# A change to a kernel

A Trainium2 kernel in Tile for eight cores. Each change is traced through the code before it is run; then its result is given, and at the end why.

## The inputs

From the reference program:

~~~python
kernel_name = 'mk_flamingo_gated_d1_seqx_r8_8afc83'
~~~

The reference program's inputs, by name, type and shape, before any split over the cores:

~~~text
x: bfloat16 [32, 56, 128]
ctx_1024: bfloat16 [32, 1500, 128]
g_xattn: bfloat16 [1]
g_ffn: bfloat16 [1]
L0_xattn_Wq: bfloat16 [128, 128]
L0_xattn_bq: bfloat16 [128]
L0_xattn_Wk: bfloat16 [128, 128]
L0_xattn_bk: bfloat16 [128]
L0_xattn_Wv: bfloat16 [128, 128]
L0_xattn_bv: bfloat16 [128]
L0_xattn_Wo: bfloat16 [128, 128]
L0_xattn_bo: bfloat16 [128]
L0_ffn_router_w: bfloat16 [160, 128]
L0_ffn_expert_bias: bfloat16 [160]
L0_ffn_w_gate: bfloat16 [160, 64, 128]
L0_ffn_w_down: bfloat16 [160, 128, 64]
L0_ffn_w_gate_shared: bfloat16 [64, 128]
L0_ffn_w_down_shared: bfloat16 [128, 64]
~~~

## The kernel

This version passes the check below.

~~~python
import numpy as np
import ml_dtypes
import concourse.tile as tile
from concourse import mybir, bass
BF = mybir.dt.bfloat16
F32 = mybir.dt.float32
AF = mybir.ActivationFunctionType
ALU = mybir.AluOpType
NB, T, C, D, H = 4, 56, 1500, 128, 16
KC, CW = 12, 125
HT = 112
NA, NBT = 168, 56
GROUPS = ((112, 0), (56, 112), (56, 168))
NE, NI = 160, 64
NJ = 80
def input_shard_spec():
    c = ("core_a", "core_b", "hbm")
    return {"x": (c, None, None), "ctx_1024": (c, None, None)}
def _consts():
    cb = np.zeros((128, 128 + 2 * T), np.float32)
    cb[:, :128] = np.eye(128)
    for s in range(2):
        for r in range(128):
            if s == 0 or r >= 32:
                cb[r, 128 + s * T + (s * 96 + r) % T] = 1.0
    cf = np.zeros((128, 8 + 64), np.float32)
    for p in range(128):
        cf[p, (p % 64) // 8] = 1.0 / np.sqrt(8.0)
        for s in range(2):
            h = (s * 96 + p) // T
            cf[p, 8 + s * 32 + h * 8:8 + s * 32 + h * 8 + 8] = 1.0
    return cb.astype(ml_dtypes.bfloat16), cf
def kernel(tc, ins, outs):
    nc = tc.nc
    cbn, cfn = _consts()
    cb_d = nc.inline_tensor(cbn, name="cst_bf")
    cf_d = nc.inline_tensor(cfn, name="cst_f32")
    with tc.sbuf_pool(name="sb", bufs=1) as sb, \
            tc.sbuf_pool(name="wk", bufs=2) as wk, \
            tc.tile_pool(name="dr", bufs=1, space=bass.MemoryType.DRAM) as dr, \
            tc.psum_pool(name="ps", bufs=3) as ps, \
            tc.psum_pool(name="ps1", bufs=1) as ps1:
        cst = sb.tile([128, 128 + 2 * T], BF, name="cst")
        cstf = sb.tile([128, 72], F32, name="cstf")
        ident = cst[:, 0:128]
        xs = sb.tile([HT, 2, D], BF, name="xs")
        xq = sb.tile([T, 2, D], BF, name="xq")
        wkT = sb.tile([128, 128], BF, name="wkT")
        wkn = sb.tile([128, 128], BF, name="wkn")
        kT = sb.tile([128, C + 3], BF, name="kT")
        QT = sb.tile([128, NB, H * T], BF, name="QT")
        wqT = sb.tile([128, 128], BF, name="wqT")
        wvT = sb.tile([128, 128], BF, name="wvT")
        woT = sb.tile([128, 128], BF, name="woT")
        ctxT = sb.tile([128, NB * C + 16], BF, name="ctxT")
        bqc = sb.tile([128, 1], BF, name="bqc")
        bvc = sb.tile([128, 1], BF, name="bvc")
        mhalf = sb.tile([128, 1], F32, name="mhalf")
        nc.vector.memset(mhalf[:], -0.5)
        zz = sb.tile([128, 512], BF, name="zz")
        nc.vector.memset(zz[:], 0.0)
        warm = sb.tile([128, 1], F32, name="warm")
        nc.scalar.activation(warm[:], mhalf[:], AF.Exp)
        nc.scalar.dma_start(out=xs[:], in_=ins["x"].rearrange("b t d -> (b t) d").rearrange("(h p) d -> p h d", p=HT))
        nc.gpsimd.dma_start(out=cst[:], in_=cb_d[:, :])
        cf = ins["ctx_1024"].rearrange("b c d -> (b c) d")
        rwT = sb.tile([128, NE], BF, name="rwT")
        wgsT = sb.tile([128, NI], BF, name="wgsT")
        wdsn = sb.tile([128, NI], BF, name="wdsn")
        wdsT = sb.tile([NI, 128], BF, name="wdsT")
        wgT = sb.tile([128, NE * NI], BF, name="wgT")
        wdn = sb.tile([128, NE, NI], BF, name="wdn")
        wdT = sb.tile([128, NJ, 128], BF, name="wdT")
        wg = ins["L0_ffn_w_gate"].rearrange("e i h -> (e i) h")
        wd = ins["L0_ffn_w_down"].rearrange("e h i -> h e i")
        def load_ctx(a, b):
            nc.sync.dma_start_transpose(out=ctxT[:, a:b], in_=cf[a:b, :])
        def load_wd(j):
            nc.sync.dma_start(out=wdn[:, j * 40:(j + 1) * 40, :], in_=wd[:, j * 40:(j + 1) * 40, :])
        load_ctx(0, 512)
        nc.sync.dma_start_transpose(out=wkT[:], in_=ins["L0_xattn_Wk"][:, :])
        nc.sync.dma_start_transpose(out=wqT[:], in_=ins["L0_xattn_Wq"][:, :])
        nc.gpsimd.dma_start(out=cstf[:], in_=cf_d[:, :])
        nc.gpsimd.dma_start(out=bqc[:], in_=ins["L0_xattn_bq"].rearrange("(p o) -> p o", o=1))
        load_ctx(512, 1504)
        nc.sync.dma_start_transpose(out=wvT[:], in_=ins["L0_xattn_Wv"][:, :])
        load_ctx(1504, 3008)
        load_wd(0)
        load_ctx(3008, 4512)
        load_wd(1)
        load_ctx(4512, 6000)
        load_wd(2)
        nc.sync.dma_start_transpose(out=woT[:], in_=ins["L0_xattn_Wo"][:, :])
        nc.sync.dma_start_transpose(out=rwT[:], in_=ins["L0_ffn_router_w"][:, :])
        nc.sync.dma_start_transpose(out=wgsT[:], in_=ins["L0_ffn_w_gate_shared"][:, :])
        nc.sync.dma_start(out=wdsn[:], in_=ins["L0_ffn_w_down_shared"][:, :])
        load_wd(3)
        for j in range(4):
            nc.sync.dma_start_transpose(out=wgT[:, j * 2560:(j + 1) * 2560], in_=wg[j * 2560:(j + 1) * 2560, :])
        for j in range(4):
            nc.sync.dma_start_transpose(out=wdT[:, j * 20:(j + 1) * 20, :],
                                        in_=wdn[:, j * 40:(j + 1) * 40, :].rearrange("h e i -> h (e i)"))
        V = sb.tile([CW, NB * KC, 4, 33], BF, name="V")
        nc.vector.memset(V[:, :, :, 32:33], 1.0)
        tg = sb.tile([128, 2], F32, name="tg")
        last = {}
        def layernorm(src, dst, n=HT):
            st = wk.tile([HT, 6], F32, name="st")
            mv = wk.tile([HT, 2], F32, name="mv")
            rs = wk.tile([HT, 1], F32, name="rs")
            nc.vector.bn_stats(out=st[0:n], in_=src)
            nc.vector.bn_aggr(out=mv[0:n], in_=st[0:n])
            nc.vector.tensor_scalar(rs[0:n], mv[0:n, 1:2], 1e-5, None, ALU.add)
            last["pow"] = nc.gpsimd.tensor_tensor(rs[0:n], rs[0:n], mhalf[0:n, :], ALU.pow)
            nc.vector.tensor_scalar(dst, src, mv[0:n, 0:1], rs[0:n], ALU.subtract, ALU.mult)
        xn1 = sb.tile([HT, 2, D], BF, name="xn1")
        xnT1 = sb.tile([128, 2, HT], BF, name="xnT1")
        qm = sb.tile([128, NB, 8 * T], BF, name="qm")
        def qt_norm(h):
            layernorm(xs[:, h, :], xn1[:, h, :])
        def qt_trans(h):
            p = ps1.tile([128, HT], BF, name="mt", tag="m")
            nc.tensor.transpose(p[:], xn1[:, h, :], ident[0:HT, 0:HT])
            nc.vector.tensor_copy(xnT1[:, h, :], p[:])
        def qt_proj(h):
            pq = ps1.tile([128, HT], F32, name="pq", tag="m")
            nc.tensor.matmul(pq[:], lhsT=wqT[:], rhs=xnT1[:, h, :], start=True, stop=True)
            for i in range(2):
                nc.vector.scalar_tensor_tensor(
                    qm[:, 2 * h + i, :].rearrange("p (j t) -> p j t", j=8),
                    pq[:, i * T:(i + 1) * T].unsqueeze(1).to_broadcast([128, 8, T]), bqc[:],
                    cstf[:, 0:8].unsqueeze(2).to_broadcast([128, 8, T]), ALU.add, ALU.mult)
        qt_norm(0)
        qt_norm(1)
        nc.gpsimd.dma_start(out=wkn[:], in_=ins["L0_xattn_Wk"][:, :])
        nc.gpsimd.dma_start(out=xq[:], in_=ins["x"].rearrange("b t d -> t b d")[:, 2:4, :])
        nc.gpsimd.dma_start(out=bvc[:], in_=ins["L0_xattn_bv"].rearrange("(p o) -> p o", o=1))
        rows = sb.tile([1, 128 + NE], BF, name="rows")
        nc.gpsimd.dma_start(out=rows[:, 0:128], in_=ins["L0_xattn_bo"].rearrange("(o p) -> o p", o=1))
        nc.gpsimd.dma_start(out=rows[:, 128:128 + NE], in_=ins["L0_ffn_expert_bias"].rearrange("(o p) -> o p", o=1))
        gg = sb.tile([128, 2], BF, name="gg")
        nc.gpsimd.dma_start(out=gg[:, 0:1], in_=ins["g_xattn"][:].partition_broadcast(128))
        nc.gpsimd.dma_start(out=gg[:, 1:2], in_=ins["g_ffn"][:].partition_broadcast(128))
        ones = sb.tile([1, 128], BF, name="ones")
        nc.gpsimd.memset(ones[:], 1.0)
        nc.gpsimd.memset(ctxT[:, NB * C:], 0.0)
        def make_k(n):
            lo, hi = (500 * n + 3 if n else 0), 500 * n + 503
            w = hi - lo
            if n:
                p = ps1.tile([128, 512], F32, name="pk", tag="m")
                nc.tensor.matmul(p[:, 0:w], lhsT=wkT[:], rhs=ctxT[:, lo:hi], start=True, stop=True)
                nc.vector.tensor_copy(kT[:, lo:hi], p[:, 0:w])
            else:
                p = ps.tile([128, 2, 512], F32, name="S", tag="S")
                nc.tensor.matmul(p[:, 0, 0:w], lhsT=wkT[:], rhs=ctxT[:, lo:hi], start=True, stop=True)
                nc.scalar.copy(kT[:, 0:256], p[:, 0, 0:256])
                nc.scalar.copy(kT[:, 256:w], p[:, 0, 256:w])
        def make_v(b, g):
            p = ps1.tile([128, 4, 128], F32, name="pv", tag="m")
            for i in range(4):
                c0 = b * C + (g * 4 + i) * CW
                nc.tensor.matmul(p[:, i, :], lhsT=ctxT[:, c0:c0 + 128], rhs=wvT[:], start=(i == 0), stop=True,
                                 skip_group_check=True)
            k0 = b * KC + g * 4
            nc.vector.tensor_copy(V[:, k0:k0 + 4, :, 0:32],
                                  p[0:CW, :, :].rearrange("p k (g j) -> p k g j", g=4))
        Ss, Es, Os = {}, {}, {}
        def make_q(b):
            p = ps.tile([128, 2, 512], F32, name="S", tag="S")
            for a in range(2):
                r = slice(64 * a, 64 * a + 64)
                nc.tensor.matmul(p[:, a, 0:448], lhsT=wkn[r, :], rhs=qm[r, b, :], start=True, stop=True)
            nc.vector.tensor_copy(QT[:, b, :].rearrange("p (a c) -> p a c", a=2), p[:, :, 0:448])
        def score(b, k):
            p = ps.tile([128, 2, 512], F32, name="S", tag="S")
            c0 = b * C + k * CW
            for a in range(2):
                if b == 0:
                    r = slice(64 * a, 64 * a + 64)
                    nc.tensor.matmul(p[:, a, 0:448], lhsT=kT[r, c0:c0 + 128], rhs=qm[r, 0, :], start=True, stop=True)
                else:
                    nc.tensor.matmul(p[:, a, 0:448], lhsT=ctxT[:, c0:c0 + 128],
                                     rhs=QT[:, b, a * 448:(a + 1) * 448], start=True, stop=True)
            Ss[b, k] = p
        def expo(b, k):
            e = wk.tile([128, H * T], BF, name="E", bufs=4)
            p = Ss.pop((b, k))
            nc.scalar.activation(e[0:CW, :].rearrange("p (a c) -> p a c", a=2), p[0:CW, :, 0:448], AF.Exp)
            Es[b, k] = e
        def av(b, k):
            if k == 0:
                Os[b] = ps1.tile([128, 8, 33], F32, name="O", tag="O")
            o, e = Os[b], Es.pop((b, k))
            for g in range(4):
                for s in range(2):
                    c0 = g * 224 + s * 96
                    nc.tensor.matmul(o[:, g * 2 + s, :], lhsT=e[0:CW, c0:c0 + 128], rhs=V[:, b * KC + k, g, :],
                                     start=(k == 0 and g == 0 and s == 0), stop=(k == KC - 1), skip_group_check=True)
        aT = sb.tile([128, NB * T], BF, name="aT")
        den = sb.tile([128, NB, 8], F32, name="den")
        oms = {}
        def finish(b):
            o = Os.pop(b)
            om = wk.tile([128, 2, 4, 32], BF, name="om")
            tmp = wk.tile([128, 4, 2, 32], F32, name="tmp")
            rec = wk.tile([128, 8], F32, name="rec")
            nc.vector.tensor_copy(den[:, b, :], o[:, :, 32])
            nc.vector.reciprocal(rec[:], den[:, b, :])
            o4 = o[:].rearrange("p (g s) j -> p g s j", s=2)
            msk = cstf[:, 8:72].rearrange("p (s j) -> p s j", s=2).unsqueeze(1).to_broadcast([128, 4, 2, 32])
            nc.vector.tensor_tensor(tmp[:], o4[:, :, :, 0:32], msk, ALU.mult)
            nc.vector.tensor_tensor(om[:].rearrange("p s g j -> p g s j"), tmp[:],
                                    rec[:].rearrange("p (g s) -> p g s", s=2).unsqueeze(3).to_broadcast([128, 4, 2, 32]),
                                    ALU.mult)
            oms[b] = om
        def finish2(b):
            om = oms.pop(b)
            pa = ps1.tile([128, T], F32, name="pa", tag="m")
            for s in range(2):
                nc.tensor.matmul(pa[:], lhsT=om[:, s, :, :].rearrange("p g j -> p (g j)"),
                                 rhs=cst[:, 128 + s * T:128 + (s + 1) * T], start=(s == 0), stop=(s == 1))
            nc.vector.tensor_scalar(aT[:, b * T:(b + 1) * T], pa[:], bvc[:], None, ALU.add)
        x2 = sb.tile([HT, 3, D], F32, name="x2")
        xT2 = sb.tile([128, 2, NB * T], BF, name="xT2")
        cbt = [sb.tile([128, NJ, n], BF, name=f"cbt{g}") for g, (n, _) in enumerate(GROUPS)]
        def boundary(g):
            n, t0 = GROUPS[g]
            xin = xs[:, 0, :] if g == 0 else xq[:, g - 1, :]
            py = ps1.tile([HT, 128], F32, name="py", tag="m")
            nc.tensor.matmul(py[0:n, :], lhsT=aT[:, t0:t0 + n], rhs=woT[:], start=True, stop=False)
            nc.tensor.matmul(py[0:n, :], lhsT=ones[:, 0:n], rhs=rows[:, 0:128], start=False, stop=True)
            nc.vector.scalar_tensor_tensor(x2[0:n, g, :], py[0:n, :], tg[0:n, 0:1], xin, ALU.mult, ALU.add)
            xn = wk.tile([HT, D], F32, name="xn")
            hl = wk.tile([HT, 2, D], BF, name="hl")
            layernorm(x2[0:n, g, :], xn[0:n, :], n)
            nc.vector.tensor_copy(hl[0:n, 0, :], xn[0:n, :])
            nc.vector.tensor_tensor(hl[0:n, 1, :], xn[0:n, :], hl[0:n, 0, :], ALU.subtract)
            yield
            pt = ps1.tile([128, 2, HT], BF, name="pt", tag="m")
            for i in range(2):
                nc.tensor.transpose(pt[:, i, 0:n], hl[0:n, i, :], ident[0:n, 0:n])
            nc.vector.tensor_copy(xT2[:, :, t0:t0 + n], pt[:, :, 0:n])
            yield
            pr = ps1.tile([HT, NE], F32, name="pr", tag="m")
            nc.tensor.matmul(pr[0:n, :], lhsT=xT2[:, 0, t0:t0 + n], rhs=rwT[:], start=True, stop=False)
            nc.tensor.matmul(pr[0:n, :], lhsT=xT2[:, 1, t0:t0 + n], rhs=rwT[:], start=False, stop=False)
            nc.tensor.matmul(pr[0:n, :], lhsT=ones[:, 0:n], rhs=rows[:, 128:128 + NE], start=False, stop=True)
            yield
            pb = wk.tile([HT, NE], F32, name="pb")
            nc.scalar.activation(pb[0:n], pr[0:n, :], AF.Tanh, scale=0.5)
            nc.vector.tensor_scalar(pb[0:n], pb[0:n], 1.0, 0.5, ALU.add, ALU.mult)
            m8 = wk.tile([HT, 8], F32, name="m8")
            nc.vector.max(out=m8[0:n], in_=pb[0:n])
            rest = wk.tile([HT, NE], F32, name="rest")
            nc.vector.match_replace(out=rest[0:n], in_to_replace=m8[0:n], in_values=pb[0:n], imm_value=0.0)
            sm = wk.tile([HT, 1], F32, name="sm")
            nc.vector.reduce_sum(out=sm[0:n], in_=m8[0:n], axis=mybir.AxisListType.X)
            nc.vector.tensor_scalar(sm[0:n], sm[0:n], 1e-9, None, ALU.add)
            rw = wk.tile([HT, 1], F32, name="rw")
            nc.vector.reciprocal(rw[0:n], sm[0:n])
            nc.vector.tensor_tensor(rest[0:n], pb[0:n], rest[0:n], ALU.subtract)
            cm = wk.tile([HT, NE], BF, name="cm")
            nc.vector.tensor_scalar(cm[0:n], rest[0:n], rw[0:n], 2.5, ALU.mult, ALU.mult)
            yield
            pc = ps1.tile([128, 2, HT], BF, name="pc", tag="m")
            nc.tensor.transpose(pc[:, 0, 0:n], cm[0:n, 0:128], ident[0:n, 0:n])
            nc.tensor.transpose(pc[0:32, 1, 0:n], cm[0:n, 128:160], ident[0:n, 0:n])
            ct = wk.tile([128, 2, HT], BF, name="ct")
            nc.vector.tensor_copy(ct[:, 0, 0:n], pc[:, 0, 0:n])
            nc.vector.tensor_copy(ct[0:32, 1, 0:n], pc[0:32, 1, 0:n])
            cd = dr.tile([2, NJ, n], BF, name=f"cd{g}")
            cde = cd[:].rearrange("a j t -> j a t")
            nc.sync.dma_start(out=cde[0:64], in_=ct[:, 0, 0:n])
            nc.sync.dma_start(out=cde[64:80], in_=ct[0:32, 1, 0:n])
            for q in range(2):
                for e in range(2):
                    nc.sync.dma_start(out=cbt[g][64 * e:64 * e + 64, q * 40:(q + 1) * 40, :],
                                                  in_=cd[:][e, q * 40:(q + 1) * 40, :].partition_broadcast(64))
            yield
        h1 = [sb.tile([128, NJ * NA], BF, name="h1a"), sb.tile([128, NJ * NBT], BF, name="h1b")]
        hs = sb.tile([NI, NB * T], BF, name="hs")
        xo = sb.tile([HT, 3, D], BF, name="xo")
        PARTS = ((NA, 0, 3), (NBT, 168, 8))
        units_of = [[(u, min(u + 2 * cpb, NJ)) for u in range(0, NJ, 2 * cpb)] for _, _, cpb in PARTS]
        Gs = {}
        def gate(h, u):
            n, t0, cpb = PARTS[h]
            ja, jb = units_of[h][u]
            p = ps.tile([128, 2, 512], F32, name="S", tag="S")
            for j in range(ja, jb):
                i = j - ja
                nc.tensor.matmul(p[:, i // cpb, (i % cpb) * n:(i % cpb + 1) * n], lhsT=wgT[:, j * 128:(j + 1) * 128],
                                 rhs=xT2[:, 0, t0:t0 + n], start=(i % cpb == 0), stop=True, skip_group_check=True)
            Gs[h, u] = p
        def gate_act(h, u):
            n, t0, cpb = PARTS[h]
            ja, jb = units_of[h][u]
            p = Gs.pop((h, u))
            hv = h1[h][:, ja * n:jb * n]
            if jb - ja > cpb:
                nc.scalar.activation(hv.rearrange("p (a c) -> p a c", a=2), p[:, :, 0:cpb * n], AF.Silu)
            else:
                nc.scalar.activation(hv, p[:, 0, 0:(jb - ja) * n], AF.Silu)
            if h == 0:
                hv3 = hv.rearrange("p (j t) -> p j t", t=n)
                nc.vector.tensor_tensor(hv3[:, :, 0:112], hv3[:, :, 0:112], cbt[0][:, ja:jb, :], ALU.mult)
                nc.vector.tensor_tensor(hv3[:, :, 112:168], hv3[:, :, 112:168], cbt[1][:, ja:jb, :], ALU.mult)
            else:
                nc.vector.tensor_tensor(hv, hv, cbt[2][:, ja:jb, :].rearrange("p j t -> p (j t)"), ALU.mult)
        def gate_shared(h):
            n, t0, _ = PARTS[h]
            p = ps1.tile([NI, NA], F32, name="psh", tag="m")
            nc.tensor.matmul(p[:, 0:n], lhsT=wgsT[:], rhs=xT2[:, 0, t0:t0 + n], start=True, stop=True)
            nc.scalar.activation(hs[:, t0:t0 + n], p[:, 0:n], AF.Silu)
        Ys = {}
        def down(h, u):
            n, t0, _ = PARTS[h]
            if u == 0:
                Ys[h] = ps1.tile([128, NA], F32, name="Y", tag="O")
                nc.tensor.matmul(Ys[h][:, 0:n], lhsT=wdsT[:], rhs=hs[:, t0:t0 + n], start=True, stop=False)
            for j in range(*units_of[h][u]):
                nc.tensor.matmul(Ys[h][:, 0:n], lhsT=wdT[:, j, :], rhs=h1[h][:, j * n:(j + 1) * n],
                                 start=False, stop=(j == NJ - 1))
        yT = sb.tile([128, NB * T], BF, name="yT")
        every = [sb.tile([n, 8, D], BF, name=f"every{g}") for g, (n, _) in enumerate(GROUPS)]
        ob = outs[0].rearrange("(r b) t d -> b t r d", r=8)
        def final(h):
            n, t0, _ = PARTS[h]
            if h == 0:
                tc.hold_ready_signals([list(range(8))], last["pow"].ins)
            nc.vector.tensor_scalar(yT[:, t0:t0 + n], Ys[h][:, 0:n], tg[:, 1:2], None, ALU.mult)
            for g in ((0, 1), (2,))[h]:
                m, c0 = GROUPS[g]
                pf = ps1.tile([HT, D], F32, name="pf", tag="m")
                nc.tensor.matmul(pf[0:m, :], lhsT=yT[:, c0:c0 + m], rhs=ident, start=True, stop=True)
                nc.vector.tensor_tensor(xo[0:m, g, :], pf[0:m, :], x2[0:m, g, :], ALU.add)
                with tc.collective(replica_groups=[list(range(8))], shared_outs=[every[g][:]], sems=1) as cc:
                    (recv,) = cc.sems
                    cc.remote_dma_broadcast_einops(every[g][:], xo[0:m, g, :], remote_sem=recv,
                                                   repeat="R p f -> S p R f")
                    cc.wait_inc(recv, 16, acquire=[every[g][:]])
                if g == 0:
                    for b in range(2):
                        nc.sync.dma_start(out=ob[b], in_=every[0][b * T:(b + 1) * T])
                else:
                    nc.sync.dma_start(out=ob[g + 1], in_=every[g][:])
        ET = mybir.EngineType
        units = [(b, k) for b in range(NB) for k in range(KC)]
        NU = len(units)
        def tr_wds():
            pw = ps1.tile([NI, 128], BF, name="pw", tag="m")
            nc.tensor.transpose(pw[:], wdsn[:], ident)
            nc.vector.tensor_copy(wdsT[:], pw[:])
        def tanh_g():
            nc.scalar.activation(tg[:], gg[:], AF.Tanh)
        jobs = {}
        def at(u, f, *a):
            jobs.setdefault(u, []).append(lambda: f(*a))
        at(0, make_k, 1)
        at(1, make_v, 0, 0)
        at(3, make_k, 2)
        at(4, make_v, 0, 1)
        at(4, tanh_g)
        at(5, qt_trans, 1)
        at(6, make_v, 0, 2)
        at(7, make_q, 1)
        at(8, make_v, 1, 0)
        at(10, qt_proj, 1)
        at(12, make_v, 1, 1)
        at(14, make_v, 1, 2)
        at(15, finish2, 0)
        at(16, tr_wds)
        at(18, make_q, 2)
        at(19, make_v, 2, 0)
        at(21, make_v, 2, 1)
        at(23, make_v, 2, 2)
        at(27, finish2, 1)
        at(31, make_q, 3)
        bg = [boundary(g) for g in range(3)]
        step = lambda g: next(bg[g])
        for u in (28, 32, 34, 36, 39):
            at(u, step, 0)
        at(30, make_v, 3, 0)
        at(33, make_v, 3, 1)
        at(37, make_v, 3, 2)
        at(40, finish2, 2)
        for u in (41, 43, 44, 45, 47):
            at(u, step, 1)
        for u, f in ((50, finish2), ):
            at(u, f, 3)
        for u in (51, 53, 54, 55, 57):
            at(u, step, 2)
        ffn = [(h, u) for h in range(2) for u in range(len(units_of[h]))]
        NF = len(ffn)
        def dummy(n, cols):
            p = ps1.tile([128, 512], F32, name="wu", tag="O")
            for _ in range(n):
                nc.tensor.matmul(p[:, 0:cols], lhsT=zz[:, 0:128], rhs=zz[:, 0:cols], start=True, stop=True)
        with tc.manual_schedule(engines={ET.PE, ET.Activation}):
            dummy(7, 512)
            make_k(0)
            dummy(2, 512)
            qt_trans(0)
            dummy(1, 256)
            qt_proj(0)
            dummy(2, 384)
            score(*units[0])
            score(*units[1])
            for u in range(NU):
                expo(*units[u])
                if u + 2 < NU:
                    score(*units[u + 2])
                else:
                    gate(*ffn[u + 2 - NU])
                if u >= 2:
                    av(*units[u - 2])
                    if units[u - 2][1] == KC - 1:
                        finish(units[u - 2][0])
                for f in jobs.get(u, ()):
                    f()
            gate_shared(0)
            av(*units[NU - 2])
            av(*units[NU - 1])
            finish(NB - 1)
            gate(*ffn[2])
            for i in range(NF):
                gate_act(*ffn[i])
                for f in jobs.get(NU + i, ()):
                    f()
                if i + 3 < NF:
                    gate(*ffn[i + 3])
                if ffn[i] == (1, 0):
                    gate_shared(1)
                if i > 1:
                    down(*ffn[i - 2])
                    if ffn[i - 1][0] == 1 and ffn[i - 2][0] == 0:
                        final(0)
            down(*ffn[NF - 2])
            down(*ffn[NF - 1])
            final(1)
~~~

## The check

Each version is built for the chip and then run in the instruction-level simulator with its race detector on. The run must end, and the outputs must be finite and agree with the reference within bounds. A version can fail by a data race, a semaphore race, a deadlock, NaN or inf, wrong values, a read of memory that it has not written, or a refusal by the build. The simulator fills memory that was never written with NaN and refuses most reads of bytes that still belong to an earlier tile. Tile gives a tile its slot at its first write; tiles of one tag take their slots in the order in which the code first writes them, while other ready work may be reordered; a deadlock over slots is found when the kernel is built. The race detector takes semaphore waits and drains, with what follows from them, as order. Queue order serves between TensorE's matmuls and transposes, except in the row-tile case below; on another engine it does not order a compute instruction's write after an earlier compute instruction's read, whatever the distance. It also counts as data races, when nothing orders them, two engines on one PSUM bank and 32-partition quadrant, reads included; two matmuls from different row tiles of one tiling mode into one bank and quadrant; and two Pool instructions in which different Q7 cores both read or both write the same 16 partitions, the cores being counted from each operand's start partition. A wait on an engine's compute instruction covers its earlier compute instructions. Most reads of SBUF or PSUM bytes last written under another tensor's name are refused, padding included.

## Change 1, to the kernel above

~~~diff
--- before.py
+++ after.py
@@ -302,49 +302,53 @@
                 nc.scalar.activation(hv.rearrange("p (a c) -> p a c", a=2), p[:, :, 0:cpb * n], AF.Silu)
             else:
                 nc.scalar.activation(hv, p[:, 0, 0:(jb - ja) * n], AF.Silu)
-            if h == 0:
-                hv3 = hv.rearrange("p (j t) -> p j t", t=n)
-                nc.vector.tensor_tensor(hv3[:, :, 0:112], hv3[:, :, 0:112], cbt[0][:, ja:jb, :], ALU.mult)
-                nc.vector.tensor_tensor(hv3[:, :, 112:168], hv3[:, :, 112:168], cbt[1][:, ja:jb, :], ALU.mult)
-            else:
-                nc.vector.tensor_tensor(hv, hv, cbt[2][:, ja:jb, :].rearrange("p j t -> p (j t)"), ALU.mult)
+        def mul(g, u):
+            m, c0 = GROUPS[g]
+            n, t0, _ = PARTS[g // 2]
+            ja, jb = units_of[g // 2][u]
+            hv = h1[g // 2][:, ja * n:jb * n].rearrange("p (j t) -> p j t", t=n)[:, :, c0 - t0:c0 - t0 + m]
+            nc.vector.tensor_tensor(hv, hv, cbt[g][:, ja:jb, :], ALU.mult)
         def gate_shared(h):
             n, t0, _ = PARTS[h]
             p = ps1.tile([NI, NA], F32, name="psh", tag="m")
             nc.tensor.matmul(p[:, 0:n], lhsT=wgsT[:], rhs=xT2[:, 0, t0:t0 + n], start=True, stop=True)
             nc.scalar.activation(hs[:, t0:t0 + n], p[:, 0:n], AF.Silu)
-        Ys = {}
-        def down(h, u):
+        Ys = []
+        def down_shared(h):
             n, t0, _ = PARTS[h]
-            if u == 0:
-                Ys[h] = ps1.tile([128, NA], F32, name="Y", tag="O")
-                nc.tensor.matmul(Ys[h][:, 0:n], lhsT=wdsT[:], rhs=hs[:, t0:t0 + n], start=True, stop=False)
+            if h == 0:
+                Ys.append(ps1.tile([128, NB * T], F32, name="Y", tag="O"))
+            nc.tensor.matmul(Ys[0][:, t0:t0 + n], lhsT=wdsT[:], rhs=hs[:, t0:t0 + n], start=(h == 0), stop=False,
+                             skip_group_check=True)
+        def down(g, u):
+            m, c0 = GROUPS[g]
+            h = g // 2
+            n, t0, _ = PARTS[h]
             for j in range(*units_of[h][u]):
-                nc.tensor.matmul(Ys[h][:, 0:n], lhsT=wdT[:, j, :], rhs=h1[h][:, j * n:(j + 1) * n],
-                                 start=False, stop=(j == NJ - 1))
+                o = j * n + c0 - t0
+                nc.tensor.matmul(Ys[0][:, c0:c0 + m], lhsT=wdT[:, j, :], rhs=h1[h][:, o:o + m],
+                                 start=False, stop=(j == NJ - 1), skip_group_check=True)
         yT = sb.tile([128, NB * T], BF, name="yT")
         every = [sb.tile([n, 8, D], BF, name=f"every{g}") for g, (n, _) in enumerate(GROUPS)]
         ob = outs[0].rearrange("(r b) t d -> b t r d", r=8)
-        def final(h):
-            n, t0, _ = PARTS[h]
-            if h == 0:
+        def final(g):
+            m, c0 = GROUPS[g]
+            if g == 0:
                 tc.hold_ready_signals([list(range(8))], last["pow"].ins)
-            nc.vector.tensor_scalar(yT[:, t0:t0 + n], Ys[h][:, 0:n], tg[:, 1:2], None, ALU.mult)
-            for g in ((0, 1), (2,))[h]:
-                m, c0 = GROUPS[g]
-                pf = ps1.tile([HT, D], F32, name="pf", tag="m")
-                nc.tensor.matmul(pf[0:m, :], lhsT=yT[:, c0:c0 + m], rhs=ident, start=True, stop=True)
-                nc.vector.tensor_tensor(xo[0:m, g, :], pf[0:m, :], x2[0:m, g, :], ALU.add)
-                with tc.collective(replica_groups=[list(range(8))], shared_outs=[every[g][:]], sems=1) as cc:
-                    (recv,) = cc.sems
-                    cc.remote_dma_broadcast_einops(every[g][:], xo[0:m, g, :], remote_sem=recv,
-                                                   repeat="R p f -> S p R f")
-                    cc.wait_inc(recv, 16, acquire=[every[g][:]])
-                if g == 0:
-                    for b in range(2):
-                        nc.sync.dma_start(out=ob[b], in_=every[0][b * T:(b + 1) * T])
-                else:
-                    nc.sync.dma_start(out=ob[g + 1], in_=every[g][:])
+            nc.vector.tensor_scalar(yT[:, c0:c0 + m], Ys[0][:, c0:c0 + m], tg[:, 1:2], None, ALU.mult)
+            pf = ps1.tile([HT, D], F32, name="pf", tag="m")
+            nc.tensor.matmul(pf[0:m, :], lhsT=yT[:, c0:c0 + m], rhs=ident, start=True, stop=True)
+            nc.vector.tensor_tensor(xo[0:m, g, :], pf[0:m, :], x2[0:m, g, :], ALU.add)
+            with tc.collective(replica_groups=[list(range(8))], shared_outs=[every[g][:]], sems=1) as cc:
+                (recv,) = cc.sems
+                cc.remote_dma_broadcast_einops(every[g][:], xo[0:m, g, :], remote_sem=recv,
+                                               repeat="R p f -> S p R f")
+                cc.wait_inc(recv, 16, acquire=[every[g][:]])
+            if g == 0:
+                for b in range(2):
+                    nc.sync.dma_start(out=ob[b], in_=every[0][b * T:(b + 1) * T])
+            else:
+                nc.sync.dma_start(out=ob[g + 1], in_=every[g][:])
         ET = mybir.EngineType
         units = [(b, k) for b in range(NB) for k in range(KC)]
         NU = len(units)
@@ -357,39 +361,38 @@
         jobs = {}
         def at(u, f, *a):
             jobs.setdefault(u, []).append(lambda: f(*a))
-        at(0, make_k, 1)
-        at(1, make_v, 0, 0)
+        at(0, make_v, 0, 0)
+        at(1, make_k, 1)
         at(3, make_k, 2)
         at(4, make_v, 0, 1)
         at(4, tanh_g)
-        at(5, qt_trans, 1)
-        at(6, make_v, 0, 2)
+        at(6, qt_trans, 1)
         at(7, make_q, 1)
-        at(8, make_v, 1, 0)
-        at(10, qt_proj, 1)
-        at(12, make_v, 1, 1)
-        at(14, make_v, 1, 2)
-        at(15, finish2, 0)
-        at(16, tr_wds)
+        at(8, make_v, 0, 2)
+        at(9, make_v, 1, 0)
+        at(11, qt_proj, 1)
+        at(13, make_v, 1, 1)
+        at(15, make_v, 1, 2)
+        at(17, finish2, 0)
         at(18, make_q, 2)
         at(19, make_v, 2, 0)
         at(21, make_v, 2, 1)
         at(23, make_v, 2, 2)
-        at(27, finish2, 1)
-        at(31, make_q, 3)
+        at(25, tr_wds)
+        at(28, finish2, 1)
+        at(30, make_q, 3)
         bg = [boundary(g) for g in range(3)]
         step = lambda g: next(bg[g])
-        for u in (28, 32, 34, 36, 39):
+        for u in (30, 34, 36, 37, 40):
             at(u, step, 0)
-        at(30, make_v, 3, 0)
-        at(33, make_v, 3, 1)
-        at(37, make_v, 3, 2)
-        at(40, finish2, 2)
-        for u in (41, 43, 44, 45, 47):
+        at(31, make_v, 3, 0)
+        at(32, make_v, 3, 1)
+        at(39, make_v, 3, 2)
+        at(41, finish2, 2)
+        for u in (43, 46, 48, 49, 53):
             at(u, step, 1)
-        for u, f in ((50, finish2), ):
-            at(u, f, 3)
-        for u in (51, 53, 54, 55, 57):
+        at(51, finish2, 3)
+        for u in (52, 56, 57, 58, 61):
             at(u, step, 2)
         ffn = [(h, u) for h in range(2) for u in range(len(units_of[h]))]
         NF = len(ffn)
@@ -411,31 +414,50 @@
                 expo(*units[u])
                 if u + 2 < NU:
                     score(*units[u + 2])
-                else:
-                    gate(*ffn[u + 2 - NU])
                 if u >= 2:
                     av(*units[u - 2])
                     if units[u - 2][1] == KC - 1:
                         finish(units[u - 2][0])
                 for f in jobs.get(u, ()):
                     f()
+                if u + 2 >= NU:
+                    gate(*ffn[u + 2 - NU])
             gate_shared(0)
             av(*units[NU - 2])
             av(*units[NU - 1])
             finish(NB - 1)
             gate(*ffn[2])
+            nA = len(units_of[0])
+            d1 = list(range(nA))
+            m1 = list(range(nA))
+            down_shared(0)
             for i in range(NF):
                 gate_act(*ffn[i])
+                mul(2 * ffn[i][0], ffn[i][1])
                 for f in jobs.get(NU + i, ()):
                     f()
+                if i == 11:
+                    gate_shared(1)
                 if i + 3 < NF:
                     gate(*ffn[i + 3])
-                if ffn[i] == (1, 0):
-                    gate_shared(1)
-                if i > 1:
-                    down(*ffn[i - 2])
-                    if ffn[i - 1][0] == 1 and ffn[i - 2][0] == 0:
-                        final(0)
-            down(*ffn[NF - 2])
-            down(*ffn[NF - 1])
-            final(1)
+                if 2 <= i < nA + 2:
+                    down(0, i - 2)
+                if i == nA:
+                    down_shared(1)
+                if i == nA + 1:
+                    final(0)
+                if i >= 8:
+                    for _ in range(2):
+                        if m1:
+                            mul(1, m1.pop(0))
+                if i >= 9:
+                    for _ in range(2):
+                        if d1:
+                            down(1, d1.pop(0))
+                if i == nA + 2:
+                    final(1)
+                if i >= nA + 2:
+                    down(2, i - 2 - nA)
+            down(2, NF - 2 - nA)
+            down(2, NF - 1 - nA)
+            final(2)
~~~

### Trace

1. Hunks in order.
 - `gate_act` loses its multiplies. `mul(g, u)` does them per token group on `h1` and `cbt[g]`.
 - `Ys` becomes one PSUM tile [128, 224] F32 of tag "O". `down_shared(h)` and `down(g, u)` write column ranges of it.
 - `final` works per group (0, 1, 2) and reads `Ys[0][:, c0:c0 + m]`.
 - The job table moves `make_k`, `make_v`, `qt_trans`, `qt_proj`, `finish2`, `tr_wds`, `make_q` and the `boundary` steps (tags "m" and "S").
 - The main loop issues `gate` after the jobs. The FFN loop is re-pipelined with the lists `m1` and `d1`.

2. Constants. `units_of[0]` is `range(0, 80, 6)`: 14 units, the last (78, 80). `units_of[1]` is `range(0, 80, 16)`: 5 units. So nA=14, NF=19, NU=48. The highest job, 61, runs at i=13, inside the loop.

3. Attention jobs: is anything read before it is traced?
 - `score(0, 4)` is issued at u=2 and reads kT 500..627; `make_k(1)` runs at u=1. `score(0, 8)` comes at u=6, `make_k(2)` at 3.
 - `av` runs at unit index plus 2. V groups (b, g) are first read at u=2, 6, 10, 14, 18, 22, 26, 30, 34, 38, 42, 46 and made at 0, 4, 8, 9, 13, 15, 19, 21, 23, 31, 32, 39.
 - `make_q` at 7, 18, 30 precedes `score` at 10, 22, 34. `make_q(2)` needs `qt_proj(1)`, at 11, which needs `qt_trans(1)`, at 6.
 - `finish` runs at 13, 25, 37 and after the loop. `finish2` runs at 17, 28, 41 and 51.
 Every write precedes its read.

4. Boundary steps. Group 0 at 30, 34, 36, 37, 40 needs aT columns 0..111, complete at 28. Group 1 at 43 needs `finish2(2)`, at 41. Group 2 at 52 needs `finish2(3)`, at 51. The first gate is at u=46 and reads xT2 columns 0..167; columns 112..167 are written by group 1's second step, also at u=46. Is the gate ahead of it? `if u + 2 >= NU:` now follows the job loop, so the gate comes after. Group 2's xT2 is written at 56 (i=8), and its first reader is `gate_shared(1)` at i=11, followed by `gate(*ffn[14])` in the same trip.

5. Tag "m" has one slot, and `pr` stays live across a yield: step three writes it, and the Tanh in step four reads it. Another "m" tile between them would block PE; that closes a cycle if ACT has to pass work that waits for later PE instructions before it reaches the Tanh. Is there such a tile?
 - Group 0, 36 to 37: `expo`, `score`, `av`, `finish(2)`; no "m" tile.
 - Group 1, 48 to 49: after the jobs of i=0 come `gate(*ffn[3])`, then `gate_act` and `mul` of i=1. `gate_shared(0)` uses "m" but precedes i=0.
 - Group 2, 57 to 58 (i=9 to 10): `gate`, `down`, `mul`; no "m" tile. `gate_shared(1)` is at i=11, after the release.
 The other "m" tiles have their readers in the function or step that writes them, so no cycle arises.

6. Tag "S", three slots. With `make_q` at u=18, the live tiles are units 19 and 20, and unit 18's slot is freed by `expo(18)`, which is traced before it. Score 21 then takes unit 19's slot after `expo(19)`. At the end, gates 0, 1, 2 take slots freed by earlier exponentials; thereafter `gate(i+3)` follows `gate_act(i)`. No wait points forward.

7. Tag "O", one slot. `down_shared(0)` first writes Y after `finish(NB - 1)`, the last reader of O for b=3. Its operand hs comes from the Silu of `gate_shared(0)`, earlier on ACT; wdsT comes from `tr_wds`, at 25. No "O" tile follows. Y is 224*4 = 896 bytes, within one bank.

8. Accumulation bits in the shared bank. `down_shared(0)` writes columns 0..167 with start true. The Trainium skill's PSUM page states that first_mm clears the bits over the whole 2 KiB bank in the written quadrants; here all four. Columns 168..223 therefore have clear bits. `down_shared(1)` has start false and overwrites there, setting them; `down(2, ...)` then adds. Groups 0 and 1 add onto the shared result in 0..167. No later start hits this bank: the later "m" tiles, pf and psh among them, and the gates belong to other tiles. The columns are disjoint, as the page requires of groups sharing a bank. The sums are right.

9. Does each group finish before its `final`?
 - Group 0: `2 <= i < nA + 2` gives units 0..13 for i=2..15; `final(0)` at i=15 stands after the down call.
 - Group 1: `mul` takes two units per trip from i=8, ending with 12 and 13 at i=14; those units' Silu ran at i=12 and 13. `down` takes two from i=9, ending at i=15. `final(1)` is at i=16.
 - Group 2: `mul(2, 0..4)` at i=14..18; `down` 0, 1, 2 at i=16..18, then `NF - 2 - nA` = 3 and 4. `final(2)` follows.
 - `down_shared(1)` at i=14 precedes `down(2, 0)`; hs columns 168..223 were traced at i=11.

10. Are cbt tiles filled before `mul`? cbt[0] is loaded by the step at 40, and `mul(0, 0)` is at i=0. cbt[1] is loaded at 53 (i=5), and `mul(1, 0)` is at i=8. cbt[2] is loaded at 61 (i=13), and `mul(2, 0)` is at i=14. The order of tracing gives Tile the dependency on the DMA.

11. Operands of `mul`. For g=1, u=13: hv is `h1[0][:, 13104:13440]` as [128, 2, 168], sliced 112:168, giving [128, 2, 56]; `cbt[1][:, 78:80, :]` is [128, 2, 56]. For g=2 the slice is 0:56 of 56. Output equals input exactly, as in the removed lines. `down(1, ...)` reads offset j*168+112, width 56, the same bytes. Silu writes whole units before either multiply, and nothing rewrites them after.

12. PSUM conflict: `final(0)` has VectorE read Y columns 0..111, then PE continues `down(1, 12)` into columns 112..167 of the same bank and quadrants. Are these ordered? Both are accesses to one tensor, and Tile orders any two engines' accesses to one bank of a tensor, columns aside. So PE waits for the read. `final(1)` against `down(2, 0)` is the same case. Can this wait close a cycle? The read needs only earlier PE writes and tg, from job 4. No.

13. Collectives. The order stays group 0, 1, 2, each with its own `every[g]` and xo slice. `hold_ready_signals` is still called once, before the first, with `last["pow"]` from group 2's layernorm at i=4, already traced by i=15. The output DMAs keep their destinations: `ob[0]`, `ob[1]` from `every[0]`, then `ob[2]`, `ob[3]`. Builder internals for ready signals are not printed; the changed lines give them no new order.

14. wk tiles with two buffers: hl and cm cross yields. Group 1's cm lives from 49 to 53, and group 2's is written at 58; group 1's hl is read at 46, group 2's is written at 52. Two slots suffice. SBUF totals do not grow.

15. Weighing: no fault was found. The riskiest new access is the VectorE read of part of Y between PE accumulations in the same bank; Tile's per-bank dependency closes it, and the single `start=(h == 0)` keeps the partial sums. A smaller doubt is that the accumulation regions differ between start and stop, for which `skip_group_check=True` is set on every one of these matmuls. The forecast is a pass.

Verdict before the run: it passes the check (chance of passing: 88 in 100).

### Result

The version passed the check.

## Why change 1 passed

A near version read memory that it had not written, or went out of bounds:

~~~text
concourse.bass_interp.WorkerFailure: Worker process crashed during simulation: 1 (exit code 1), 2 (exit code 1), 3 (exit code 1), 4 (exit code 1), 5 (exit code 1), 6 (exit code 1), 7 (exit code 1), 8 (exit code 1)
Worker 1 raised RuntimeError: Attempt to read data for sbuf tensor xT2_200 (id: 47) accessed memory that's partially uninitialized
(The other workers' errors are in this exception's `raised`, and on stderr.)
~~~

From that version to this one:

~~~diff
--- before.py
+++ after.py
@@ -303,10 +303,10 @@
             else:
                 nc.scalar.activation(hv, p[:, 0, 0:(jb - ja) * n], AF.Silu)
-            if h == 0:
-                hv3 = hv.rearrange("p (j t) -> p j t", t=n)
-                nc.vector.tensor_tensor(hv3[:, :, 0:112], hv3[:, :, 0:112], cbt[0][:, ja:jb, :], ALU.mult)
-                nc.vector.tensor_tensor(hv3[:, :, 112:168], hv3[:, :, 112:168], cbt[1][:, ja:jb, :], ALU.mult)
-            else:
-                nc.vector.tensor_tensor(hv, hv, cbt[2][:, ja:jb, :].rearrange("p j t -> p (j t)"), ALU.mult)
+        def mul(g, u):
+            m, c0 = GROUPS[g]
+            n, t0, _ = PARTS[g // 2]
+            ja, jb = units_of[g // 2][u]
+            hv = h1[g // 2][:, ja * n:jb * n].rearrange("p (j t) -> p j t", t=n)[:, :, c0 - t0:c0 - t0 + m]
+            nc.vector.tensor_tensor(hv, hv, cbt[g][:, ja:jb, :], ALU.mult)
         def gate_shared(h):
             n, t0, _ = PARTS[h]
@@ -389,6 +389,6 @@
         at(32, make_v, 3, 1)
         at(39, make_v, 3, 2)
-        at(42, finish2, 2)
-        for u in (44, 47, 49, 50, 53):
+        at(41, finish2, 2)
+        for u in (43, 46, 48, 49, 53):
             at(u, step, 1)
         at(51, finish2, 3)
@@ -415,6 +415,4 @@
                 if u + 2 < NU:
                     score(*units[u + 2])
-                else:
-                    gate(*ffn[u + 2 - NU])
                 if u >= 2:
                     av(*units[u - 2])
@@ -423,4 +421,6 @@
                 for f in jobs.get(u, ()):
                     f()
+                if u + 2 >= NU:
+                    gate(*ffn[u + 2 - NU])
             gate_shared(0)
             av(*units[NU - 2])
@@ -430,7 +430,9 @@
             nA = len(units_of[0])
             d1 = list(range(nA))
+            m1 = list(range(nA))
             down_shared(0)
             for i in range(NF):
                 gate_act(*ffn[i])
+                mul(2 * ffn[i][0], ffn[i][1])
                 for f in jobs.get(NU + i, ()):
                     f()
@@ -445,4 +447,8 @@
                 if i == nA + 1:
                     final(0)
+                if i >= 8:
+                    for _ in range(2):
+                        if m1:
+                            mul(1, m1.pop(0))
                 if i >= 9:
                     for _ in range(2):
~~~

The easiest place to break is the first `gate`. It reads `rhs=xT2[:, 0, t0:t0 + n]` with t0=0 and n=168, so it needs group 1's columns 112..167. Those come from that group's second step, `nc.vector.tensor_copy(xT2[:, :, t0:t0 + n], pt[:, :, 0:n])`.

With NU=48, the first gate belongs to u=46. In the passing version `for u in (43, 46, 48, 49, 53):` puts that step at u=46, and `if u + 2 >= NU:` stands after the job loop, so the write is traced first.

In the near version the step sat at 47 in `(44, 47, 49, 50, 53)`, and the gate stood in the `else:` ahead of the jobs. The gates of u=46 and u=47 were both traced before the write. In straight code, and unless a dependency is added by hand, Tile makes a read wait only for a write that comes earlier in the code. The message, "sbuf tensor xT2_200 ... partially uninitialized", fits: columns 0..111 were written, 112..167 were not. The message names no instruction; the other readers of xT2 traced by then, group 0's `pr` matmuls, take only written columns, so the gate at u=46 is the first read that fits.

Both edits count: 46 with the old order, or the new order with 47, would still put the first gate before the write (not run). The near version held a second early read, which the message does not show: its `gate_act` multiplied by `cbt[1][:, ja:jb, :]` from i=0, while the step at 53 (i=5) fills `cbt[1]`; `mul` and `m1` move that read to i=8. The deciding rule, no read of unwritten memory, comes from the check and the message; the order comes from the code.

On a chip. No chip run of this version is shown, and a pass in the simulator leaves that open.

The trace in hindsight. The forecast was right. Step 4 decided it: it asked whether the u=46 gate precedes the write of columns 112..167 and closed it with the moved `if u + 2 >= NU:`. Step 15 instead ranked the shared Y bank as riskiest; the near run points to xT2. One statement in step 4 is false: the first reader of group 2's xT2 columns is not `gate_shared(1)` at i=11 but the `pr` matmul of that group's third step, at 57 (i=9); it also follows the write at 56, so the conclusion holds. Step 13 left the builder's handling of ready signals open as unprinted; the pass settles that, and step 15's doubt about `skip_group_check=True`, for the simulator and the build only.

To carry over. When work is rescheduled in a Tile loop, find for each reader of a tile filled in column ranges its trip and its place within the trip, and those of the last writer of the columns it reads; a job in the same trip helps only if it is traced before the reader.
